# A change to a kernel

A Trainium2 kernel in raw Bass. Each change is traced through the code before it is run; then its result is given, and at the end why.

## The inputs

The reference program's inputs, by name, type and shape:

~~~text
x: float32 [2, 512, 128]
ctx_768: float32 [2, 154, 96]
L0_xattn_Wq: float32 [128, 128]
L0_xattn_bq: float32 [128]
L0_xattn_Wk: float32 [96, 128]
L0_xattn_bk: float32 [128]
L0_xattn_Wv: float32 [96, 128]
L0_xattn_bv: float32 [128]
L0_xattn_Wo: float32 [128, 128]
L0_xattn_bo: float32 [128]
L0_ffn_w_gate: int32 [384, 128]
L0_ffn_w_up: int32 [384, 128]
L0_ffn_w_down: int32 [128, 384]
L1_xattn_W_d2v: float32 [128, 96]
L1_xattn_b_d2v: float32 [128]
L1_xattn_W_img: float32 [128, 128]
L1_xattn_b_img: float32 [128]
L1_xattn_W_txt: float32 [128, 128]
L1_xattn_b_txt: float32 [128]
L1_xattn_W_att0: float32 [64, 128]
L1_xattn_b_att0: float32 [64]
L1_xattn_W_att1: float32 [64, 128]
L1_xattn_b_att1: float32 [64]
L1_xattn_W_f1: float32 [512, 256]
L1_xattn_b_f1: float32 [512]
L1_xattn_W_f2: float32 [128, 512]
L1_xattn_b_f2: float32 [128]
L1_ffn_sim_matrix: float32 [128, 16]
L1_ffn_gates: float32 [16]
L1_ffn_q_proj: float32 [16, 128, 128]
L1_ffn_k_proj: float32 [16, 128, 128]
L1_ffn_v_proj: float32 [16, 128, 128]
L1_ffn_o_proj: float32 [16, 128, 128]
~~~

## The kernel

This version passes the check below. Parts that the changes do not touch are left out, as marked.

~~~python
from contextlib import ExitStack
import concourse.bass as bass
from concourse import mybir
F32 = mybir.dt.float32
BF16 = mybir.dt.bfloat16
F32R = mybir.dt.float32r
I32 = mybir.dt.int32
ALU = mybir.AluOpType
ACT = mybir.ActivationFunctionType
AX = mybir.AxisListType
EPS_LN = 1e-5
CLAMP = 10000.0
MAGIC = 12582912.0
NEG = -1.0e30
R = 128
def build(nc, x, ctx_kv, Wq, bq, Wk, bk, Wv, bv, Wo, bo, w_gate, w_up, w_down,
          W_d2v, b_d2v, W_img, b_img, W_txt, b_txt, W_att0, b_att0, W_att1, b_att1,
          W_f1, b_f1, W_f2, b_f2, sim_matrix, gates, q_proj, k_proj, v_proj, o_proj, out):
    B, T, C = x.shape
    NK, CK = ctx_kv.shape[1:]
    NT = B * T // R
    TB = T // R
# ... lines 23 to 25 left out
    NG = H // HG
# ... lines 27 to 34 left out
    HC = w_gate.shape[0] // R
    FC = W_f1.shape[0] // R
    E = sim_matrix.shape[1]
    HA = W_att0.shape[0]
# ... lines 39 to 41 left out
    with ExitStack() as stack:
        def sb(name, shape, dt=F32):
            return stack.enter_context(nc.sbuf_tensor(name, shape, dt))
        early = ExitStack()
        def eb(name, shape, dt=F32):
            return early.enter_context(nc.sbuf_tensor(name, shape, dt))
        attn_only = ExitStack()
        def ab(name, shape, dt=F32):
            return attn_only.enter_context(nc.sbuf_tensor(name, shape, dt))
        sems = {}
        def S(name):
            if name not in sems:
                sems[name] = stack.enter_context(nc.semaphore(name))
            return sems[name]
        def low_ready(m):
            if m < 2 * E:
                return S("xlo"), m + 1
            if m % 2:
                return S("xlo_gpsimd"), (m - 2 * E + 1) // 2
            return S("xlo"), 2 * E + (m - 2 * E) // 2 + 1
# ... lines 62 to 67 stand in the diff
        headmask = sb("headmask", [R, HG])
        causal = sb("causal", [R, R])
        down16 = sb("down16", [R, E])
        half = sb("half", [R, NT])
        X = sb("X", [R, NT, C])
        XN = sb("XN", [R, NT, C])
        XNT = sb("XNT", [R, NT * R])
# ... lines 75 to 79 left out
        SEL = sb("SEL", [96, E, R], BF16)
# ... lines 81 to 102 left out
        CM = eb("CM", [R, B, CK])
        CT = eb("CT", [KT, B, CK])
        ctxT = eb("ctxT", [CK, B, NK])
        ctxTail = eb("ctxTail", [CK, B, HG, KP])
        Wq_s = eb("Wq_s", [R, C])
        Wk_s = eb("Wk_s", [CK, C])
        Wv_s = eb("Wv_s", [CK, C])
        Wo_s = eb("Wo_s", [R, C])
        cols = eb("cols", [R, 8])
        bfc = eb("bfc", [R, FC])
        rows_b = eb("rows_b", [R, 3, C])
        WGi = eb("WGi", [R, 3, HC, C], I32)
        WGf = eb("WGf", [R, 3, HC, C])
        SG = eb("SG", [R, 2, T])
        HH = eb("HH", [R, HC, T])
        WGT = eb("WGT", [R, 3, HC, R])
        WL = [eb("WL0", [R, CK]), eb("WL1", [R, C]), eb("WL2", [R, C]), eb("WL3", [R, C]), eb("WL4", [R, C]),
              eb("WL5", [R, FC * 2 * C]), eb("WL6", [R, FC * R])]
# ... lines 121 to 128 stand in the diff
        amax = eb("amax", [R, 6])
        grow = eb("grow", [1, 6])
        isc = eb("isc", [R, 6])
        rinv = eb("rinv", [R, 6])
        osc = eb("osc", [R, 8])
        rounded = eb("rounded", [R, NC])
        QC = eb("QC", [CK, NC], BF16)
        VIS = eb("VIS", [R, NC])
        QV = eb("QV", [R, NC], BF16)
        IMG = eb("IMG", [R, NC])
        QI = eb("QI", [R, NC], BF16)
        KA = [eb(f"KA{l}", [R, B, NK]) for l in range(2)]
        KKm = [eb(f"KKm{l}", [R, B, R]) for l in range(2)]
# ... lines 142 to 147 stand in the diff
        f1b = eb("f1b", [R, FC, B])
        QT = WGf[:, :, :, :].rearrange("p a k c -> p (a k c)")[:, 0:NT * R]
        QTh = ab("QTh", [R, NT * R], F32R)
        QTl = ab("QTl", [R, NT * R], F32R)
# ... lines 152 to 171 left out
        QH = eb("QH", [R, FC, NT * R], BF16)
        HT = eb("HT", [R, FC, NT * R])
# ... lines 174 to 204 left out
        def _(sp):
            for b in range(B):
                sp.dma_start(X[:, b * TB:(b + 1) * TB, :], x[b].rearrange("(i p) c -> p i c", p=R)).then_inc(S("ld_x"), 16)
# ... lines 208 to 212 left out
            for k, v in enumerate((bq, bk)):
# ... lines 214 to 217 left out
            for k, v in enumerate((b_d2v, b_img, b_txt)):
                sp.dma_start(cols[:, 2 + k:3 + k], v.rearrange("(p o) -> p o", o=1)).then_inc(S("ld_bl"), 16)
            for k, v in enumerate((b_att0, b_att1)):
# ... lines 221 to 226 left out
            sp.dma_start(sigg[:, :], gates.rearrange("(o c) -> o c", o=1).to_broadcast([R, E])).then_inc(S("ld_sim"), 16)
# ... lines 228 to 235 left out
            for b in range(B):
                sp.wait_ge(S("out_ready"), b + 1)
                sp.dma_start(out[b].rearrange("(i p) c -> p i c", p=R), X[:, b * TB:(b + 1) * TB, :]).then_inc(S("st_out"), 16)
            sp.wait_ge(S("st_out"), 16 * B)
        @block.gpsimd
        def _(pool):
            chain = [0]
            def link(ins):
                chain[0] += 1
                ins.then_inc(S("p_chain"), 1)
                pool.wait_ge(S("p_chain"), chain[0])
            pool.memset(ident[:, :], 0.0).then_inc(S("p_chain"), 1)
            pool.memset(ones[:, :], 1.0).then_inc(S("p_chain"), 1)
# ... lines 249 to 252 left out
            link(pool.affine_select(out=ident[:, :], in_=ident[:, :], compare_op=ALU.not_equal, fill=1.0, base=0,
                                    pattern=[[-1, R]], channel_multiplier=1))
            pool.tensor_copy(identb[:, :], ident[:, :]).then_inc(S("consts"), 1)
# ... lines 256 to 265 left out
            def rsqrt(dst, src, tmp, eps, ready, done, k, n):
                pool.wait_ge(ready, k)
                link(pool.tensor_scalar(tmp, src, 1.0, eps, ALU.mult, ALU.add))
                pool.tensor_tensor(dst, tmp, half[0:n, 0:1].to_broadcast(list(dst.shape)) if dst.shape[1] > NT else
                                   half[0:n, 0:dst.shape[1]], ALU.pow).then_inc(done, 1)
            def ln_batch(stage, b):
                sl = slice(b * TB, (b + 1) * TB)
                rsqrt(rstd[:, sl], mv[:, sl, 1], vare[:, sl], EPS_LN, S(f"ln{stage}_var"), S(f"ln{stage}_rstd"), b + 1, R)
            def ln_rstd(stage):
                for b in range(B):
                    ln_batch(stage, b)
# ... lines 277 to 283 left out
            for k in range(3):
                part = SEL[32 * k:32 * k + 32, :, :]
                link(pool.affine_select(out=part, in_=part, compare_op=ALU.not_equal, fill=1.0, base=0,
# ... lines 287 to 290 left out
            for n in range(NT * NG):
# ... lines 292 to 294 left out
                if n == 1:
                    pool.wait_ge(S("ld_wo"), 32)
                    pool.tensor_tensor(XB[:, :, :], X[:, :, :], rows_b[:, 1, :].unsqueeze(1).to_broadcast([R, NT, C]), ALU.add).then_inc(S("xb"), 1)
                if n in (3, 5, 7, 9):
                    spread_keys(1, (n - 3) // 2)
                if n == NG * TB + 8:
                    ln_batch(2, 0)
# ... lines 302 to 304 left out
                link(pool.tensor_tensor(simr[:, k:k + NT], SIM2[:, k:k + NT], half[:, :], ALU.pow))
            pool.tensor_tensor(SIMN[:, :], SIM[:, :], simr[:, :], ALU.mult).then_inc(S("simn"), 1)
            ln_batch(2, 1)
            ln_rstd(3)
# ... lines 309 to 319 stand in the diff
                    pool.wait_ge(S("expert"), m - NX + 1)
# ... lines 321 to 327 stand in the diff
                pool.wait_ge(S("o_hi"), e // 4 + 1)
                pool.tensor_tensor(OEl[:, e:e + 4, :], OE[:, e:e + 4, :], OEh[:, e:e + 4, :].bitcast(F32), ALU.subtract).then_inc(S("o_lo"), 1)
            for m in range(2 * E + 1, 4 * E, 2):
# ... lines 331 to 336 stand in the diff
            last.then_inc(S("stack"), 1)
            act.dma_start(WL[5][:, :].rearrange("p (k c) -> p k c", k=FC), W_f1.rearrange("(k p) c -> p k c", p=R)).then_inc(S("ld_wl"), 16)
            act.dma_start(WL[6][:, :], W_f2).then_inc(S("ld_wl"), 16)
            for j, w in enumerate((W_d2v, W_img, W_txt)):
                act.dma_start(WL[j][:, :], w).then_inc(S("ld_wl"), 16)
            for j, w in enumerate((W_att0, W_att1)):
                for d in range(2):
                    act.dma_start(WL[3 + j][d * HA:(d + 1) * HA, :], w).then_inc(S("ld_wl"), 16)
            def magnitudes(js):
                act.wait_ge(S("ld_wl"), 16 * 9)
                for j in js:
                    last = act.activation(WLa[:, 0:WL[j].shape[1]], WL[j][:, :], ACT.Abs, accum_out=wsum[:, j:j + 1])
                    last.then_inc(S("wabs"), 1)
                    act.wait_ge(S("wabs"), js.index(j) + 1)
            def query_stack(b, g, k):
                act.wait_ge(S("q_stack"), NG * b + g + 1)
                act.activation(QS[:, g, b * T:(b + 1) * T], bank(k), ACT.Copy).then_inc(S("qs"), 1)
            act.wait_ge(S("keys"), 1)
            act.activation(KTh[:, :, :], KTs[:, :, :], ACT.Copy).then_inc(S("k_hi"), 1)
            for b in range(B):
                act.wait_ge(S("q"), b + 1)
                act.activation(QTh[:, b * T:(b + 1) * T], QT[:, b * T:(b + 1) * T], ACT.Copy).then_inc(S("q_hi"), 1)
                if b == 0:
                    for g in range(NG):
                        act.wait_ge(S("k_stack_ps"), g + 1)
                        act.activation(KS[:, g, :, :].rearrange("p b k -> p (b k)"), bank(g, NC), ACT.Copy).then_inc(S("k_stack"), 1)
# ... lines 363 to 368 left out
            for n in range(NT * NG + 2):
# ... lines 370 to 376 left out
                if n >= 1 and n - 1 < NT * NG:
# ... lines 378 to 380 left out
                        act.wait_ge(S("pv"), m - 1)
                    act.activation(PT0[:, m % 2, :], PS[:, 4:6, :].rearrange("p a b -> p (a b)")[:, 0:(HG + 1) * R],
                                   ACT.Copy).then_inc(S("probsT"), 1)
                if n == NT * NG - 1:
# ... lines 385 to 395 stand in the diff
                    if l:
                        act.wait_ge(S("p1_turned"), b + 1)
                    for i in range(TB):
                        t = b * TB + i
# ... lines 400 to 402 left out
                for b in range(B):
                    act.wait_ge(S("p1_turned"), 2 * l + b + 1)
                    act.activation(PX1[:, b * T:(b + 1) * T], bank(6 + b, rows=KT), ACT.Copy).then_inc(S("p1_tail"), 1)
            act.wait_ge(S("f1b"), 1)
            for n in range(B * FC):
                b, k = divmod(n, FC)
# ... lines 409 to 412 left out
            for n in range(B * FC):
                b, k = divmod(n, FC)
                if n % 3:
                    ht = HT[:, k, b * T:(b + 1) * T]
                    act.activation(ht, ht, ACT.Copy, scale=rinv[:, 5:6], bias=MAGIC).then_inc(S("h_rnd"), 1)
            def squares(b):
                for i in range(b * TB, (b + 1) * TB):
# ... lines 420 to 422 left out
                    act.activation(sq[:, :], XN[:, i, :], ACT.Square, accum_out=ssq[:, i:i + 1]).then_inc(S("ssq"), 1)
# ... lines 424 to 428 left out
            def high_part(m):
# ... lines 430 to 432 left out
                act.activation(XEh[:, m % NX, :], XE[:, m % NX, :], ACT.Copy).then_inc(S("xhi"), 1)
            def weight_high(e):
                act.activation(WEh[:, e, :, :], WE[:, e, :, :], ACT.Copy).then_inc(S("w_hi"), 1)
            def causal_scalar(b, t):
                k0 = 3 * b
                if 1 <= t < TB + 1:
# ... lines 439 to 443 left out
                    act.activation(PCT[:, n % 2, 0:(q + 1) * R], bank(k0 + 1, (q + 1) * R), ACT.Copy).then_inc(S("pcT"), 1)
# ... lines 445 to 451 left out
                if t == 0:
                    act.wait_ge(S("v_turned"), b + 1)
                    act.activation(VV[:, b * TB:(b + 1) * TB, :].rearrange("p i c -> p (i c)"), bank(k0 + 2), ACT.Copy).then_inc(S("vv"), 1)
# ... lines 455 to 458 left out
                weight_high(e)
            high_part(0)
            for m in range(4 * E):
# ... lines 462 to 470 stand in the diff
                if ph == 1 and e % 4 == 0:
                    act.activation(OEh[:, e:e + 4, :], OE[:, e:e + 4, :], ACT.Copy).then_inc(S("o_hi"), 1)
                if ph in (1, 2) and e == 0:
                    b = ph - 1
                    act.wait_ge(S("expert"), m)
                    act.activation(qkT[:, 0, b * T:(b + 1) * T], bank(3 * b), ACT.Copy).then_inc(S("qkv_out"), 1)
                    if b:
                        act.wait_ge(S("v_turned"), b)
                    act.activation(VC[:, :], bank(3 * b + 2), ACT.Copy).then_inc(S("qkv_out"), 1)
                if ph in (1, 2) and 1 <= e <= TB + 4:
                    causal_scalar(ph - 1, e - 1)
                if ph == 3 and e == 0:
                    act.wait_ge(S("expert"), m)
                    act.activation(OC[:, :], bank(0), ACT.Copy).then_inc(S("oc"), 1)
            act.wait_ge(S("expert"), 4 * E)
            act.wait_ge(S("oc_turned"), 1)
            act.activation(OC[:, :], bank(1), ACT.Copy).then_inc(S("oc"), 1)
        @block.tensor
        def _(pe):
            def turn(dst, src, n=R, idn=ident):
                return pe.transpose(dst, src, idn[0:n, 0:n])
            def ln_turn_batch(stage, b, k):
                for i in range(TB):
                    t = b * TB + i
                    pe.wait_ge(S(f"ln{stage}_xn"), t + 1)
                    last = turn(bank(k, R, i * R), XN[:, t, :])
                last.then_inc(S(f"ln{stage}_T"), 1)
            def ln_turn(stage, banks):
                for b in range(B):
                    ln_turn_batch(stage, b, banks[b])
            pe.wait_ge(S("consts"), 3)
            pe.wait_ge(S("ld_ctx"), 32)
            for b in range(B):
                turn(bank(0, KM, b * NK, CK), CM[:, b, :])
                last = turn(bank(0, KT, b * NK + KM, CK), CT[:, b, :], KT)
            last.then_inc(S("ctxT_ps"), 1)
            ln_turn(1, [1, 2])
# ... lines 508 to 514 left out
            for b in range(B):
                pe.wait_ge(S("ln1_XT"), b + 1)
                pe.matmul(bank(6 + b), Wq_s[:, :], XNT[:, b * T:(b + 1) * T], start=True, stop=True).then_inc(S("q_ps"), 1)
# ... lines 518 to 537 left out
            def scores(n):
                i, g = divmod(n, NG)
# ... lines 540 to 562 left out
            def pv(n):
                i, g = divmod(n, NG)
# ... lines 565 to 584 left out
            def turn_weights_a():
# ... lines 586 to 588 left out
                for m in range(3):
                    for k in range(HC):
                        last = turn(bank(m, R, k * R), WGf[:, m, k, :])
                last.then_inc(S("wgT_ps"), 1)
                for j in range(5):
                    o = WL[j].shape[1]
                    last = turn(bview(3, R, j * R, o), WQb[j][:, 0:o], R, identb)
                last.then_inc(S("wterT_ps"), 1)
            def turn_weights_b():
                pe.wait_ge(S("wgT"), 3)
                for k in range(FC * 2):
                    turn(bview(0, R, k * R), WQb[5][:, k * R:(k + 1) * R], R, identb)
                for k in range(FC):
                    last = turn(bview(1, R, k * R), WQb[6][:, k * R:(k + 1) * R], R, identb)
                last.then_inc(S("wterT_ps"), 1)
            def bview(k, n, off, rows=R):
                return bank(k).bitcast(BF16)[0:rows, off:off + n]
            def column_turn(k):
# ... lines 607 to 616 stand in the diff
            def context_step(t):
                if t in (3, 6):
                    column_turn(t // 3)
                if t in (4, 7):
                    spread(t // 3)
                if t == 2:
                    pe.wait_ge(S("qx0"), 1)
                    pe.wait_ge(S("x1"), NT)
                    pe.matmul(bank(7, NC), WQT[0][:, :], QC[:, :], start=True, stop=True).then_inc(S("bn0"), 1)
                if t == 5:
                    pe.wait_ge(S("qx1"), 1)
                    pe.matmul(bank(7, NC), WQT[1][:, :], QV[:, :], start=True, stop=True).then_inc(S("bn1"), 1)
                if t == 8:
                    pe.wait_ge(S("qx2"), 1)
                    for l in range(2):
                        pe.matmul(bank(7 - l, NC), WQT[3 + l][:, :], QI[:, :], start=True, stop=True).then_inc(S("bn_kv"), 1)
                if t == 9:
                    pe.wait_ge(S("ka"), 2)
                    for l in range(2):
                        for b in range(B):
                            turn(bank(6, R, (2 * l + b) * R), KA[l][:, b, 0:KM])
                            last = turn(bank(7, R, (2 * l + b) * R, KT), KA[l][:, b, KM:NK])
                    last.then_inc(S("kk_ps"), 1)
            def ffn_step(b, t):
                if t == 0:
                    if b:
                        pe.wait_ge(S("ln2_XT"), b)
                    else:
                        pe.wait_ge(S("probsT"), NT * NG)
                    for i in range(TB):
                        pe.wait_ge(S("ln2_xn"), b * TB + i + 1)
                        last = turn(bank(4, R, i * R), XN[:, b * TB + i, :])
                    last.then_inc(S("ln2_T"), 1)
                elif t <= HC:
                    k = t - 1
                    n = b * HC + k
                    if t == 1:
                        pe.wait_ge(S("ln2_XT"), b + 1)
                    if n == 0:
                        pe.wait_ge(S("wterT"), 3)
                    if n >= 2:
                        pe.wait_ge(S("hid"), n - 1)
                    for m in range(2):
                        last = pe.matmul(bank(2 * (n % 2) + m), WGT[:, m, k, :], XNT[:, b * T:(b + 1) * T], start=True, stop=True)
                    last.then_inc(S("gate"), 1)
                else:
                    if b:
                        pe.wait_ge(S("x2"), b)
                    pe.wait_ge(S("hid"), (b + 1) * HC)
                    for i in range(TB):
                        for k in range(HC):
                            last = pe.matmul(bank(5, C, i * R), HH[:, k, i * R:(i + 1) * R], WGT[:, 2, k, :], start=k == 0, stop=k == HC - 1)
                    last.then_inc(S("ffn"), 1)
            for n in range(NT * NG + 8):
                if n < NT * NG:
                    scores(n)
                if n == 2:
                    pe.wait_ge(S("wabs"), 7)
                    pe.wait_ge(S("sim2"), 1)
                    pe.matmul(bank(7, 7), ones[:, :], wsum[:, :], start=True, stop=True)
                    pe.matmul(bank(7, E, R), ones[:, :], SIM2[:, :], start=True, stop=True).then_inc(S("sums_ps"), 1)
# ... lines 678 to 690 left out
                    project((n - 11) // NG)
                if n == NT * NG + 3:
                    turn_weights_b()
                if n == NT * NG + 4:
# ... lines 695 to 710 stand in the diff
                    pe.wait_ge(S("fused"), 2 * l + b + 1)
                    for i in range(TB):
                        last = pe.matmul(bank(2 * b + i // 2, NK, (i % 2) * NK), FT[:, (b * TB + i) * R:(b * TB + i + 1) * R], KA[l][:, b, :],
                                         start=True, stop=True)
# ... lines 715 to 729 left out
            for k in range(FC):
                last = pe.matmul(bank(5, B, k * B), WQT[5][:, 2 * k + 1, :], QA[:, :], start=True, stop=True)
            last.then_inc(S("bn_avg"), 1)
            for n in range(B * FC):
                b, k = divmod(n, FC)
# ... lines 735 to 737 left out
                pe.matmul(bank(n % 4), WQT[5][:, 2 * k, :], QX[:, b * T:(b + 1) * T], start=True, stop=True).then_inc(S("h_sum"), 1)
            spread_max(5)
            for i in range(NT):
                if i % TB == 0:
                    pe.wait_ge(S("qh"), FC * (i // TB + 1))
                for k in range(FC):
                    last = pe.matmul(bank(4 * (i // TB), C, (i % TB) * R), QH[:, k, i * R:(i + 1) * R], WQT[6][:, k, :], start=k == 0, stop=k == FC - 1)
                if i % TB == TB - 1:
                    last.then_inc(S("bn_f2"), 1)
            def gate_logits(b):
                pe.wait_ge(S("simn"), 1)
                pe.wait_ge(S("ln4_XT"), b + 1)
                for i in range(TB):
                    t = b * TB + i
                    last = pe.matmul(bank(7 - 3 * b, E, i * E), XNT[:, t * R:(t + 1) * R], SIMN[:, :], start=True, stop=True)
# ... lines 753 to 758 left out
            ln_turn_batch(4, 0, 2)
# ... lines 760 to 770 left out
            def expert(m):
                ph, e = divmod(m, E)
# ... lines 773 to 824 left out
                    last.then_inc(S("aoT_ps"), 1)
            turn_gates(0)
            pe.wait_ge(S("rwT"), 1)
            for m in range(3):
# ... lines 829 to 837 stand in the diff
                if m == E - 3:
                    pe.wait_ge(S("rwT"), 2)
                if m + 3 < 4 * E:
                    weights_row(m + 3)
# ... lines 842 to 848 left out
        def _(v):
            chain = [0]
            def link(ins):
                chain[0] += 1
                ins.then_inc(S("v_chain"), 1)
                v.wait_ge(S("v_chain"), chain[0])
            def ln_stats(stage, i):
                link(v.bn_stats(stats[:, i, :], X[:, i, :]))
                a = v.bn_aggr(mv[:, i, :], stats[:, i, :])
                if i % TB == TB - 1:
                    a.then_inc(S(f"ln{stage}_var"), 1)
                else:
                    link(a)
            def ln_stats_batch(stage, b):
                tiles = range(b * TB, (b + 1) * TB)
                for i in tiles:
                    last = v.bn_stats(stats[:, i, :], X[:, i, :])
# ... lines 866 to 868 left out
                last.then_inc(S(f"ln{stage}_var"), 1)
            def ln_norm(stage, i):
                v.wait_ge(S(f"ln{stage}_rstd"), i // TB + 1)
                v.tensor_scalar(XN[:, i, :], X[:, i, :], mv[:, i, 0:1], rstd[:, i:i + 1], ALU.subtract, ALU.mult)\
                    .then_inc(S(f"ln{stage}_xn"), 1)
            def ln_out(stage, b, k):
                v.wait_ge(S(f"ln{stage}_T"), b + 1)
                v.tensor_copy(XNT[:, b * T:(b + 1) * T], bank(k)).then_inc(S(f"ln{stage}_XT"), 1)
# ... lines 877 to 888 left out
            cps = bank(0, NC, 0, CK).rearrange("p (b k) -> p b k", b=B)
            v.tensor_copy(ctxT[:, :, :], cps).then_inc(S("ctxT"), 1)
            for b in range(B):
                v.tensor_copy(ctxTail[:, b, :, 0:KT], cps[:, b, KM:NK].unsqueeze(1).to_broadcast([CK, HG, KT])).then_inc(S("ctxT"), 1)
            for b in range(B):
                for i in range(b * TB, (b + 1) * TB):
                    ln_norm(1, i)
            for b in range(B):
                ln_out(1, b, 1 + b)
# ... lines 898 to 924 left out
            def mean_magnitudes():
                v.wait_ge(S("sums_ps"), 1)
                for j in range(7):
                    last = v.tensor_scalar(wsc[:, j:j + 1], bank(7, 1, j), 1.0 / (R * WL[j].shape[1]), 1e-5, ALU.mult, ALU.max)
# ... lines 929 to 939 left out
            def row_max(n):
                v.wait_ge(S("clipped"), n + 1)
                v.tensor_reduce(mx[:, n % NS, :], SCL[:, n % NS, :, :], AX.X, ALU.max).then_inc(S("rowmax"), 1)
# ... lines 943 to 954 left out
            def add_residual(i):
# ... lines 956 to 958 left out
                v.tensor_tensor(X[:, i, :], bank(7, C, R), XB[:, i, :], ALU.add).then_inc(S("x1"), 1)
                v.wait_ge(S("x1"), i + 1)
                ln_stats(2, i)
            pieces = [(j, c, min(c + 2 * R, WL[j].shape[1])) for j in range(7) for c in range(0, WL[j].shape[1], 2 * R)]
            def ternary(k):
                j, c0, c1 = pieces[k]
                link(v.tensor_scalar(WLt[:, 0:c1 - c0], WL[j][:, c0:c1], wth[:, 1, j:j + 1], None, ALU.is_lt))
                v.scalar_tensor_tensor(WQb[j][:, c0:c1], WL[j][:, c0:c1], wth[:, 0, j:j + 1], WLt[:, 0:c1 - c0],
                                       ALU.is_gt, ALU.subtract).then_inc(S("wter"), 1)
                v.wait_ge(S("wter"), k + 1)
            cT = ctxT[:, :, :].rearrange("p b k -> p (b k)")
            def context_largest():
                link(v.memset(amax[:, :], 0.0))
# ... lines 972 to 981 stand in the diff
                link(v.tensor_scalar(tmp, src, rinv[0:src.shape[0], k:k + 1], MAGIC, ALU.mult, ALU.add))
                v.tensor_scalar(dst, tmp, MAGIC, 127.0, ALU.subtract, ALU.min).then_inc(done, 1)
            def context_step(t):
                if t in (3, 6):
                    largest(t // 3)
                if t == 1:
                    step_size(0)
                    quantise(QC[:, :], cT, rounded[0:CK, 0:NC], 0, S("qx0"))
                    link(v.tensor_tensor(osc[:, 0:1], isc[:, 0:1], wsc[:, 0:1], ALU.mult))
                if t == 2:
                    v.wait_ge(S("bn0"), 1)
                    link(v.tensor_scalar(VIS[:, :], bank(7, NC), osc[:, 0:1], cols[:, 2:3], ALU.mult, ALU.add))
                    v.tensor_reduce(amax[:, 1:2], VIS[:, :], AX.X, ALU.max, apply_absolute_value=True).then_inc(S("amax"), 1)
                if t == 4:
                    step_size(1)
                    quantise(QV[:, :], VIS[:, :], rounded[:, 0:NC], 1, S("qx1"))
                    link(v.tensor_tensor(osc[:, 1:2], isc[:, 1:2], wsc[:, 1:2], ALU.mult))
                if t == 5:
                    v.wait_ge(S("bn1"), 1)
                    link(v.tensor_scalar(IMG[:, :], bank(7, NC), osc[:, 1:2], cols[:, 3:4], ALU.mult, ALU.add))
                    v.tensor_reduce(amax[:, 2:3], IMG[:, :], AX.X, ALU.max, apply_absolute_value=True).then_inc(S("amax"), 1)
                    link(v.tensor_reduce(avg[:, :], IMG[:, :].rearrange("p (b k) -> p b k", b=B), AX.X, ALU.add))
                    link(v.tensor_scalar(avg[:, :], avg[:, :], 1.0 / NK, None, ALU.mult))
                if t == 7:
                    step_size(2)
                    quantise(QI[:, :], IMG[:, :], rounded[:, 0:NC], 2, S("qx2"))
                    for l in range(2):
                        link(v.tensor_tensor(osc[:, 3 + l:4 + l], isc[:, 2:3], wsc[:, 3 + l:4 + l], ALU.mult))
                if t == 8:
                    for l in range(2):
                        v.wait_ge(S("bn_kv"), l + 1)
                        v.tensor_scalar(KA[l][:, :, :].rearrange("p b k -> p (b k)"), bank(7 - l, NC), osc[:, 3 + l:4 + l],
                                        cols[:, 5 + l:6 + l], ALU.mult, ALU.add).then_inc(S("ka"), 1)
                if t == 9:
                    v.wait_ge(S("kk_ps"), 1)
                    for l in range(2):
                        v.tensor_copy(KKm[l][:, :, :].rearrange("p b c -> p (b c)"), bank(6, B * R, 2 * l * R))
                        v.tensor_copy(KKt[l][:, :, :].rearrange("p b c -> p (b c)"), bank(7, B * R, 2 * l * R, KT)).then_inc(S("kk"), 1)
            def ffn_weights():
# ... lines 1021 to 1043 stand in the diff
                    if b:
                        v.wait_ge(S("ffn"), b)
                    v.tensor_tensor(HH[:, k, :], SG[:, n % 2, :], bank(2 * (n % 2) + 1), ALU.mult).then_inc(S("hid"), 1)
                else:
                    v.wait_ge(S("ffn"), b + 1)
                    xb = X[:, b * TB:(b + 1) * TB, :].rearrange("p i c -> p (i c)")
                    v.tensor_tensor(xb, xb, bank(5), ALU.add).then_inc(S("x2"), 1)
                    v.wait_ge(S("x2"), b + 1)
                    ln_stats_batch(3, b)
# ... lines 1053 to 1055 left out
            for n in range(NT * NG + 8):
# ... lines 1057 to 1071 left out
                    mean_magnitudes()
                if n == 5:
                    largest(0)
                if n == 7:
# ... lines 1076 to 1086 stand in the diff
                    ternary(2 * (n // 4 - 1) + n % 4 - 1)
                if NG * TB + 11 <= n < NG * TB + 11 + TB:
# ... lines 1089 to 1106 stand in the diff
            v.wait_ge(S("ln3_XT"), 2)
            for b in range(B):
                sl = slice(b * T, (b + 1) * T)
                quantise(QX[:, sl], XNT[:, sl], RND[:, sl], 3, S("qx3"))
# ... lines 1111 to 1113 left out
            for l in range(2):
                for b in range(B):
                    tb = slice(b * TB, (b + 1) * TB)
                    v.wait_ge(S("s1"), 2 * l + b + 1)
                    link(v.tensor_reduce(mx1[:, tb], PS[:, 2 * b:2 * b + 2, 0:2 * NK].rearrange("p a (i k) -> p a i k", i=2), AX.X, ALU.max))
# ... lines 1119 to 1128 left out
                for b in range(B):
# ... lines 1130 to 1132 left out
                    if l:
                        v.wait_ge(S("fused"), 2 * (l + 1) + b + 1)
                        v.tensor_reduce(avga[:, 1 + b:2 + b], ft, AX.X, ALU.max, apply_absolute_value=True)
            link(v.tensor_reduce(avga[:, 0:1], avg[:, :], AX.X, ALU.max, apply_absolute_value=True))
            v.tensor_reduce(amax[:, 4:5], avga[:, :], AX.X, ALU.max).then_inc(S("amax"), 1)
            largest(4)
            step_size(4)
            link(v.tensor_tensor(osc[:, 5:6], isc[:, 4:5], wsc[:, 5:6], ALU.mult))
# ... lines 1141 to 1145 left out
            for k in range(FC):
                last = v.tensor_scalar(f1b[:, k, :], bank(5, B, k * B), osc[:, 5:6], bfc[:, k:k + 1], ALU.mult, ALU.add)
            last.then_inc(S("f1b"), 1)
            for n in range(B * FC):
                b, k = divmod(n, FC)
                v.wait_ge(S("h"), n + 1)
                last = v.tensor_reduce(hmx[:, n:n + 1], HT[:, k, b * T:(b + 1) * T], AX.X, ALU.max)
            link(last)
            v.tensor_reduce(amax[:, 5:6], hmx[:, :], AX.X, ALU.max).then_inc(S("amax"), 1)
            largest(5)
            step_size(5)
            link(v.tensor_tensor(osc[:, 6:7], isc[:, 5:6], wsc[:, 6:7], ALU.mult))
            def take_hidden(b):
                for k in range(FC):
                    n = b * FC + k
# ... lines 1161 to 1166 left out
            def add_hidden(b):
                v.wait_ge(S("bn_f2"), b + 1)
                sl = slice(b * TB, (b + 1) * TB)
                link(v.scalar_tensor_tensor(X[:, sl, :].rearrange("p i c -> p (i c)"), bank(4 * b), osc[:, 6:7],
# ... lines 1171 to 1175 left out
            def gates(b, part):
# ... lines 1177 to 1179 left out
                if part == 0:
                    add_hidden(b)
                if part == 1:
                    for i in range(b * TB, (b + 1) * TB):
                        ln_norm(4, i)
                if part == 2:
                    ln_out(4, b, 2 + b)
                if part == 3:
# ... lines 1188 to 1192 left out
                    link(v.tensor_reduce(r1[:, tb], LG[:, tb, :], AX.X, ALU.max))
                if part == 4:
# ... lines 1195 to 1197 left out
                if part in (4, 6):
                    src, dst = (LG, fb) if part == 4 else (g2, msk)
                    if part == 6:
                        link(v.tensor_reduce(r1[:, tb], g2[:, tb, :], AX.X, ALU.max))
                    link(v.tensor_tensor(g1[:, tb, :], src[:, tb, :], wide(r1), ALU.is_ge))
                    link(v.tensor_tensor(g1[:, tb, :], g1[:, tb, :], down16[:, :].unsqueeze(1).to_broadcast([R, TB, E]), ALU.mult))
                if part in (5, 7):
                    dst = fb if part == 5 else msk
                    link(v.tensor_reduce(rn[:, tb], g1[:, tb, :], AX.X, ALU.max))
                    link(v.tensor_tensor(dst[:, tb, :], g1[:, tb, :], wide(rn), ALU.is_ge))
                if part == 5:
                    link(v.scalar_tensor_tensor(g2[:, tb, :], fb[:, tb, :], NEG, LG[:, tb, :], ALU.mult, ALU.add))
                if part == 8:
# ... lines 1211 to 1213 left out
                if part == 9:
                    v.wait_ge(S("gexp"), b + 1)
                    link(v.tensor_tensor(g3[:, tb, :], g3[:, tb, :], msk[:, tb, :], ALU.mult))
                    link(v.tensor_reduce(r2[:, tb], g3[:, tb, :], AX.X, ALU.add))
                    link(v.reciprocal(r1[:, tb], r2[:, tb]))
                    link(v.tensor_tensor(RW[:, tb, :], g3[:, tb, :], wide(r1), ALU.mult))
                if part == 10:
# ... lines 1221 to 1223 left out
                    link(v.tensor_copy(rws[1], g1[:, tb, :]))
                    v.tensor_tensor(rws[2], g1[:, tb, :], rws[1], ALU.subtract).then_inc(S("rw_parts"), 1)
                if part == 11:
                    v.wait_ge(S("rwT_ps"), b + 1)
# ... lines 1228 to 1233 stand in the diff
                src = XNT if ph < 2 else AOT
                v.wait_ge(S("wrow"), m + 1)
                if ph >= 2 and m % E == 0:
                    v.wait_ge(S("aoT"), b + 1)
# ... lines 1238 to 1247 left out
            def causal_vector(b, t):
# ... lines 1249 to 1254 left out
                if t < TB:
# ... lines 1256 to 1259 left out
                    link(v.tensor_reduce(cmx[:, n:n + 1], bank(k0, (t + 1) * R), AX.X, ALU.max))
# ... lines 1261 to 1264 left out
            def add_out(b):
                v.wait_ge(S("oc_turned"), b + 1)
                xb = X[:, b * TB:(b + 1) * TB, :].rearrange("p i c -> p (i c)")
# ... lines 1268 to 1270 left out
            low_part(0)
            for m in range(4 * E):
                ph, e = divmod(m, E)
                if m + 2 < 4 * E:
# ... lines 1275 to 1282 stand in the diff
                if ph in (1, 2) and 1 <= e <= TB + 4:
                    causal_vector(ph - 1, e - 1)
                if ph == 3 and e == 2:
                    add_out(0)
# ... lines 1287 to 1293 left out
def kernel(**inputs):
# ... lines 1295 to 1300 left out
    for name in _INS:
        a = _np.ascontiguousarray(inputs[name])
        arrays[f"in_{name}"] = a
        args.append(nc.dram_tensor(f"in_{name}", a.shape, _mybir.dt.from_np(a.dtype), kind="ExternalInput").ap())
    shape = tuple(inputs['x'].shape)
    args.append(nc.dram_tensor("out_0", shape, _mybir.dt.float32, kind="ExternalOutput").ap())
# ... lines 1307 to 1309 left out
~~~

## The check

Each version is built for the chip and then run in the instruction-level simulator with its race detector on. The run must end, and the outputs must be finite and agree with the reference within bounds. A version can fail by a data race, a semaphore race, a deadlock, NaN or inf, wrong values, a read of memory that it has not written, or a refusal by the build. The simulator fills memory that was never written with NaN and refuses most reads of bytes that still belong to an earlier tile.

## Change 1, to the kernel above

~~~diff
--- before.py
+++ after.py
@@ -62,6 +62,7 @@
         PS = stack.enter_context(nc.psum_tensor("PS", [R, 8, 512], F32))
         def bank(k, n=512, off=0, rows=R):
             return PS[0:rows, k, off:off + n]
+        max_bank = [7, 6, 6, 2, 6, 6]
         ident = sb("ident", [R, R])
         identb = sb("identb", [R, R], BF16)
         ones = sb("ones", [R, R])
@@ -121,8 +122,8 @@
         WQb = [eb(f"WQb{j}", list(WL[j].shape), BF16) for j in range(7)]
         WLt = eb("WLt", [R, FC * 2 * C], BF16)
         WLa = WLt
-        WQT = [eb("WQT0", [CK, R], BF16), eb("WQT1", [R, R], BF16), eb("WQT2", [R, R], BF16), eb("WQT3", [R, R], BF16),
-               eb("WQT4", [R, R], BF16), eb("WQT5", [R, FC * 2, R], BF16), eb("WQT6", [R, FC, R], BF16)]
+        WQTs = eb("WQTs", [R, 4, R], BF16)
+        WQT = [eb("WQT0", [CK, R], BF16)] + [WQTs[:, j, :] for j in range(4)] + [eb("WQT5", [R, FC * 2, R], BF16), eb("WQT6", [R, FC, R], BF16)]
         wsum = eb("wsum", [R, 7])
         wsc = eb("wsc", [R, 7])
         wth = eb("wth", [R, 2, 7])
@@ -142,6 +143,7 @@
         KKt = [eb(f"KKt{l}", [KT, B, R]) for l in range(2)]
         avg = eb("avg", [R, B])
         avga = eb("avga", [R, 1 + B])
+        xmx = eb("xmx", [R, B])
         hmx = eb("hmx", [R, B * FC])
         avgr = eb("avgr", [R, B])
         QA = eb("QA", [R, B], BF16)
@@ -309,11 +311,11 @@
             pool.wait_ge(S("ld_bl"), 16 * 9)
             pool.wait_ge(S("x2"), B)
             pool.tensor_tensor(XB[:, :, :], X[:, :, :], rows_b[:, 2, :].unsqueeze(1).to_broadcast([R, NT, C]), ALU.add).then_inc(S("xb"), 1)
-            def ln4_roots(b):
+            def row_roots(b):
                 sl = slice(b * TB, (b + 1) * TB)
-                ln_batch(4, b)
                 rsqrt(rn[:, sl], ssq[:, sl], vare[:, sl], 1e-12, S("ssq"), S("rn"), TB * (b + 1), R)
-            ln4_roots(0)
+            ln_batch(4, 0)
+            row_roots(0)
             def low_part(m):
                 pool.wait_ge(S("xhi"), m + 1)
                 if m >= NX:
@@ -321,7 +323,9 @@
                 pool.tensor_tensor(XEl[:, m % NX, :], XE[:, m % NX, :], XEh[:, m % NX, :].bitcast(F32), ALU.subtract).then_inc(S("xlo_gpsimd"), 1)
             for e in range(E):
                 if e == 2:
-                    ln4_roots(1)
+                    ln_batch(4, 1)
+                if e == 6:
+                    row_roots(1)
                 pool.wait_ge(S("w_hi"), e + 1)
                 pool.tensor_tensor(WEl[:, e, :, :], WE[:, e, :, :], WEh[:, e, :, :].bitcast(F32), ALU.subtract).then_inc(S("w_lo"), 1)
             for e in range(0, E, 4):
@@ -331,6 +335,8 @@
                 low_part(m)
         @block.scalar
         def _(act):
+            def bview(k, n, off, rows=R):
+                return bank(k).bitcast(BF16)[0:rows, off:off + n]
             act.wait_ge(S("consts"), 1)
             for k, keep in enumerate((1, 1, 0, 0, 1, 1, 0, 1, 0, 1)):
                 last = act.activation(STACK[:, :, k, :], ident[:, :].rearrange("p (g q) -> p g q", g=NG), ACT.Copy, scale=float(keep))
@@ -385,11 +391,25 @@
                     act.wait_ge(S("wgT_ps"), 1)
                     for m in range(3):
                         act.activation(WGT[:, m, :, :].rearrange("p k c -> p (k c)"), bank(m, HC * R), ACT.Copy).then_inc(S("wgT"), 1)
+                    act.wait_ge(S("wterT_ps"), 1)
+                    act.activation(WQT[0][:, :], bview(3, R, 0, CK), ACT.Copy)
+                    act.activation(WQTs[:, :, :].rearrange("p j c -> p (j c)"), bview(3, 4 * R, R), ACT.Copy).then_inc(S("wterT"), 1)
+            def take_tokens(stage, b, k):
+                act.wait_ge(S(f"ln{stage}_T"), b + 1)
+                act.activation(XNT[:, b * T:(b + 1) * T], bank(k), ACT.Copy).then_inc(S(f"ln{stage}_XT"), 1)
+            take_tokens(2, 0, 4)
+            act.wait_ge(S("wterT_ps"), 2)
+            act.activation(WQT[5][:, :, :].rearrange("p k c -> p (k c)"), bview(0, FC * 2 * R, 0), ACT.Copy).then_inc(S("wterT"), 1)
+            act.activation(WQT[6][:, :, :].rearrange("p k c -> p (k c)"), bview(1, FC * R, 0), ACT.Copy).then_inc(S("wterT"), 1)
             for n in range(B * HC):
                 act.wait_ge(S("gate"), n + 1)
                 if n >= 2:
                     act.wait_ge(S("hid"), n - 1)
                 act.activation(SG[:, n % 2, :], bank(2 * (n % 2)), ACT.Silu).then_inc(S("silu"), 1)
+                if n == HC - 1:
+                    take_tokens(2, 1, 4)
+            take_tokens(3, 0, 4)
+            take_tokens(3, 1, 5)
             for l in range(2):
                 for b in range(B):
                     act.wait_ge(S("nm1"), 2 * l + b + 1)
@@ -462,9 +482,9 @@
                 ph, e = divmod(m, E)
                 if m + 1 < 4 * E:
                     high_part(m + 1)
-                if m == 1:
+                if m == 3:
                     squares(1)
-                if m == 5:
+                if m == 7:
                     gate_exponentials(1)
                 if ph == 0 and e + 2 < E:
                     weight_high(e + 2)
@@ -607,10 +627,10 @@
                 pe.wait_ge(S("amax"), k + 1)
                 if k == 0:
                     pe.wait_ge(S("sim_sum"), 1)
-                pe.transpose(bank(6 + (k == 0), R, 0, 1), amax[:, k:k + 1], ident[:, :]).then_inc(S("mxT"), 1)
+                pe.transpose(bank(max_bank[k], R, 0, 1), amax[:, k:k + 1], ident[:, :]).then_inc(S("mxT"), 1)
             def spread(k):
                 pe.wait_ge(S("mxr"), k + 1)
-                pe.matmul(bank(6 + (k == 0), 1), ones[0:1, :], grow[0:1, k:k + 1], start=True, stop=True).then_inc(S("mxb"), 1)
+                pe.matmul(bank(max_bank[k], 1), ones[0:1, :], grow[0:1, k:k + 1], start=True, stop=True).then_inc(S("mxb"), 1)
             def spread_max(k):
                 column_turn(k)
                 spread(k)
@@ -695,16 +715,19 @@
                     ffn_step(0, 0)
                 if n == NT * NG + 6:
                     ffn_step(0, 1)
-            for t in range(2, 2 * (HC + 2)):
-                ffn_step(*divmod(t, HC + 2))
-                context_step(t)
-            pe.wait_ge(S("kk"), 2)
-            ln_turn(3, [0, 1])
+            for c, step in enumerate(((0, 2), (0, 3), (1, 0), (1, 1), (0, 4), (1, 2), (1, 3), (1, 4))):
+                ffn_step(*step)
+                context_step(c + 2)
+                if step == (1, 3):
+                    ln_turn_batch(3, 0, 4)
+            pe.wait_ge(S("x2"), B)
+            ln_turn_batch(3, 1, 5)
             spread_max(3)
             for b in range(B):
                 pe.wait_ge(S("qx3"), b + 1)
                 if b == 0:
                     pe.wait_ge(S("ln3_XT"), 2)
+                    pe.wait_ge(S("kk"), 2)
                 pe.matmul(bank(4 + b), WQT[2][:, :], QX[:, b * T:(b + 1) * T], start=True, stop=True).then_inc(S("bn_txt"), 1)
             for l in range(2):
                 for b in range(B):
@@ -829,9 +852,9 @@
                 weights_row(m)
             for m in range(4 * E):
                 ph, e = divmod(m, E)
-                if m == 2:
+                if m == 3:
                     ln_turn_batch(4, 1, 3)
-                if m == 4:
+                if m == 5:
                     gate_logits(1)
                 if m == 12:
                     turn_gates(1)
@@ -972,10 +995,10 @@
                 v.tensor_reduce(amax[0:CK, 0:1], cT, AX.X, ALU.max, apply_absolute_value=True).then_inc(S("amax"), 1)
             def largest(k):
                 v.wait_ge(S("mxT"), k + 1)
-                v.tensor_reduce(grow[0:1, k:k + 1], bank(6 + (k == 0), R, 0, 1), AX.X, ALU.max).then_inc(S("mxr"), 1)
+                v.tensor_reduce(grow[0:1, k:k + 1], bank(max_bank[k], R, 0, 1), AX.X, ALU.max).then_inc(S("mxr"), 1)
             def step_size(k):
                 v.wait_ge(S("mxb"), k + 1)
-                link(v.tensor_scalar(isc[:, k:k + 1], bank(6 + (k == 0), 1), 1e-8, 1.0 / 127.0, ALU.max, ALU.mult))
+                link(v.tensor_scalar(isc[:, k:k + 1], bank(max_bank[k], 1), 1e-8, 1.0 / 127.0, ALU.max, ALU.mult))
                 v.reciprocal(rinv[:, k:k + 1], isc[:, k:k + 1]).then_inc(S("sc"), 1)
                 v.wait_ge(S("sc"), k + 1)
             def quantise(dst, src, tmp, k, done):
@@ -1021,23 +1044,8 @@
                 v.wait_ge(S("ld_ffn"), 48)
                 v.tensor_scalar(WGf[:, :, :, :].rearrange("p a k c -> p (a k c)"), WGi[:, :, :, :].rearrange("p a k c -> p (a k c)"),
                                 1.0 / 127.0, None, ALU.mult).then_inc(S("wg_f"), 1)
-            def bview(k, n, off, rows=R):
-                return bank(k).bitcast(BF16)[0:rows, off:off + n]
-            def take_ternary_a():
-                v.wait_ge(S("wterT_ps"), 1)
-                for j in range(5):
-                    o = WL[j].shape[1]
-                    last = v.tensor_copy(WQT[j][:, :], bview(3, R, j * R, o))
-                last.then_inc(S("wterT"), 1)
-            def take_ternary_b():
-                v.wait_ge(S("wterT_ps"), 2)
-                v.tensor_copy(WQT[5][:, :, :].rearrange("p k c -> p (k c)"), bview(0, FC * 2 * R, 0)).then_inc(S("wterT"), 1)
-                v.tensor_copy(WQT[6][:, :, :].rearrange("p k c -> p (k c)"), bview(1, FC * R, 0)).then_inc(S("wterT"), 1)
             def ffn_step(b, t):
-                if t == 0:
-                    v.wait_ge(S("ln2_T"), b + 1)
-                    v.tensor_copy(XNT[:, b * T:(b + 1) * T], bank(4)).then_inc(S("ln2_XT"), 1)
-                elif t <= HC:
+                if t <= HC:
                     k = t - 1
                     n = b * HC + k
                     v.wait_ge(S("silu"), n + 1)
@@ -1076,11 +1084,6 @@
                     context_step(1)
                 if n == NT * NG - 3:
                     ffn_weights()
-                if n == NT * NG + 3:
-                    take_ternary_a()
-                if n == NT * NG + 4:
-                    take_ternary_b()
-                    ffn_step(0, 0)
                 if n == NT * NG + 7:
                     ffn_step(0, 1)
                 if n >= 5 and n % 4 in (1, 2) and 2 * (n // 4 - 1) + n % 4 - 1 < len(pieces):
@@ -1089,18 +1092,32 @@
                     ln_norm(2, n - NG * TB - 11)
             for i in range(TB, NT):
                 ln_norm(2, i)
-            for t in range(2, 2 * (HC + 2)):
-                ffn_step(*divmod(t, HC + 2))
-                context_step(t)
+            for step in (2, 3):
+                ffn_step(0, step)
+                context_step(step)
+            context_step(4)
+            context_step(5)
+            ffn_step(0, 4)
+            context_step(6)
+            ffn_step(1, 1)
+            context_step(7)
+            ffn_step(1, 2)
+            context_step(8)
+            for i in range(TB):
+                ln_norm(3, i)
+            ffn_step(1, 3)
+            v.wait_ge(S("ln3_xn"), TB)
+            v.tensor_reduce(xmx[:, 0:1], XN[:, 0:TB, :].rearrange("p i c -> p (i c)"), AX.X, ALU.max, apply_absolute_value=True)
+            ffn_step(1, 4)
             v.wait_ge(S("gate_exp"), 1)
             link(v.tensor_scalar(sigg[:, :], sigg[:, :], 1.0, None, ALU.add))
             link(v.reciprocal(sigg[:, :], sigg[:, :]))
-            for i in range(NT):
+            for i in range(TB, NT):
                 ln_norm(3, i)
             v.wait_ge(S("ln3_xn"), NT)
-            v.tensor_reduce(amax[:, 3:4], XN[:, :, :].rearrange("p i c -> p (i c)"), AX.X, ALU.max, apply_absolute_value=True).then_inc(S("amax"), 1)
-            for b in range(B):
-                ln_out(3, b, b)
+            link(v.tensor_reduce(xmx[:, 1:2], XN[:, TB:NT, :].rearrange("p i c -> p (i c)"), AX.X, ALU.max, apply_absolute_value=True))
+            v.tensor_reduce(amax[:, 3:4], xmx[:, :], AX.X, ALU.max).then_inc(S("amax"), 1)
+            context_step(9)
             largest(3)
             step_size(3)
             link(v.tensor_tensor(osc[:, 2:3], isc[:, 3:4], wsc[:, 2:3], ALU.mult))
@@ -1228,6 +1245,7 @@
                     v.tensor_copy(RWT[:, b * T:(b + 1) * T], bank(6 - b).bitcast(BF16)[0:96, 0:T]).then_inc(S("rwT"), 1)
             for part in range(12):
                 gates(0, part)
+            beside = [(0,), (1,), (), (2,), (), (3,), (4,), (5,), (6,), (7, 8), (9,), (10,), (11,), (), (), ()]
             def weigh(m):
                 ph = m // E
                 b = ph % 2
@@ -1275,8 +1293,8 @@
                     weigh(m + 2)
                 if m + 1 < 4 * E:
                     low_part(m + 1)
-                if m < 12:
-                    gates(1, m)
+                for part in beside[m] if m < E else ():
+                    gates(1, part)
                 if ph in (1, 2) and e == 0:
                     v.wait_ge(S("expert"), m)
                     v.tensor_copy(qkT[:, 1, (ph - 1) * T:ph * T], bank(3 * (ph - 1) + 1)).then_inc(S("qkv_out"), 1)
~~~

### Trace

**Step 1. Hunks in order.**
- `max_bank = [7, 6, 6, 2, 6, 6]`: only k=3 moves, from bank 6 to bank 2.
- `WQT1..4` become slices of `WQTs [R,4,R]`; `xmx [R,B]` is new.
- Pool: `ln4_roots` splits into `ln_batch(4,1)` at e=2 and `row_roots(1)` at e=6.
- Scalar: gets `bview`, the ternary copies (`wterT`), and `take_tokens` for stages 2 and 3 (`ln2_XT`, `ln3_XT`). `squares(1)` moves to m=3, `gate_exponentials(1)` to m=7.
- Tensor: new FFN order, stage 3 turned into banks 4 and 5, `kk` wait moved later, `ln_turn_batch(4,1,3)` at m=3, `gate_logits(1)` at m=5.
- Vector: loses those copies, gets a new FFN/context order, a two-part maximum in `xmx`, and `beside` for `gates(1, part)`.

The step list implies HC=3. B=2, and `beside` has 16 entries for E=16.

**Step 2. Ternary weights.** The turns write `bview(3, R, j*R, o)`. Scalar reads columns 0..R on CK rows into `WQT[0]`, then R..5R on R rows into `WQTs`. Slice j-1 holds matrix j, so the list still has seven entries in order. Those are 2-byte PSUM reads at even offsets with an SBUF output, which are legal. Does the first copy need its own increment? ScalarE is a strict FIFO, and `last.then_inc(S("stack"), 1)` after a loop relies on the same thing. `wterT` totals 1+2=3, matching `pe.wait_ge(S("wterT"), 3)` at n=0, which also guards the rewriting of banks 0 to 3. `wterT_ps` 1 comes from the same function as `wgT_ps`, with no wait between them, so the extra Scalar wait adds no cycle.

**Step 3. Vector's removed waits.** Gone are `wterT_ps` 1 and 2, `ln2_T` 1 and 2, and `ln3_T` 1 and 2. `ln2_T` protected XN against overwriting. Stage 3 now writes XN[0:4] before `ffn_step(1,3)`. By then Vector has waited on `silu` and `ffn` 1, both downstream of the stage 2 turns for batch 0. XN[4:8] is written after `ffn` 2, and tensor had issued the batch 1 turns earlier. PE matmuls complete in program order, so both writes are ordered.

**Step 4. XNT and bank 4.** `take_tokens(2,0,4)` waits for `ln2_T` 1; the old XNT readers (the q matmuls) precede those turns on tensor. `ffn_step(1,0)` waits for `ln2_XT` 1 before rewriting bank 4. `ffn_step(1,1)` waits for `ln2_XT` 2, so `ln_turn_batch(3,0,4)` finds bank 4 read out. `take_tokens(3,0,4)` overwrites XNT[0:T] after turns that follow every batch 0 gate matmul. Bank 5 holds the batch 1 FFN until `pe.wait_ge(S("x2"), B)`, then receives batch 1. Vector's quantise reads XNT after `v.wait_ge(S("ln3_XT"), 2)`. The `bn_txt` matmuls into banks 4 and 5 wait for the same count.

**Step 5. Do the new FFN orders deadlock?**
- Tensor: (0,2) c2, (0,3) c3, (1,0) c4, (1,1) c5, (0,4) c6, (1,2) c7, (1,3) c8, turn 3/0, (1,4) c9.
- Vector: (0,2) c2, (0,3) c3, c4, c5, (0,4), c6, (1,1), c7, (1,2), c8, norms, (1,3), max, (1,4).
- c3: `amax` 2 comes from Vector c2. c4: `mxr` 2 comes from Vector c3.
- Tensor (1,1), n=3, needs `hid` 2 and `ln2_XT` 2. Scalar supplies the latter after silu 3, and Vector's c5 needs nothing later.
- Tensor (0,4) needs `hid` 3, supplied. Vector (0,4) gets `ffn` 1, so HH is overwritten by (1,1) only after it was read.
- Tensor (1,2) needs `hid` 3. Vector c7 then gets `mxb` 3. Tensor (1,3) needs `hid` 4, from Vector (1,1), issued before c7.
- Tensor c8 needs `qx2`, from Vector c7. The turn needs `ln3_xn` 4, given after c8 through Pool's `ln3_rstd` 1, which rests on `ln3_var` 1 from (0,4).
- Tensor (1,4) needs `x2` 1 and `hid` 6. Both arrive.

Silu n=3 waits for `hid` 2, and n=5 for `hid` 4. No cycle appears.

**Step 6. Maximum and bank 2.** The first `xmx` reduce carries no increment. Later linked Vector instructions are waited on before `xmx` is read, and the queue is FIFO; the `hmx` loop, where only the last is linked, has the same form. Both columns are written before `xmx[:, :]` is reduced, and the maximum of two absolute maxima is the same value. `amax` reaches 4 for `column_turn(3)`. Bank 2 was last read by silu n=5, covered by `hid` 6. Its new contents are read before `qx3`, which tensor awaits before the `s1` matmuls rewrite it. Meanwhile banks 6 and 7 hold the `kk` turns until c9 on Vector; `kk` 2 is awaited before `bn_txt`, so later use of bank 6 is clear. Vector c9 needs only tensor c9, which needs only `ka` 2.

**Step 7. Gates beside the experts.** All of 0..11 occur once, in order.
- Part 0 at m=0 gives `ln4_var` 2. Pool's `ln_batch(4,1)` at e=2 needs it. Part 1 at m=1 follows.
- Part 2 at m=3 waits for `ln4_T` 2, from tensor's m=3, placed ahead of `expert(3)`. Vector has by then supplied `weigh` up to 5.
- Part 3 at m=5 needs the logits from tensor's m=5, which need `ln4_XT` 2 from m=3. Its wait on `rn` is left out. Should it sit here, Pool reaches e=6 after `w_hi` 6, and Scalar's m=3 supplies both weight 5 and `squares(1)`. Scalar's m=3 needs `XE` 4, weighed at Vector's m=2. That closes.
- `gate_exponentials(1)` at m=7 has hidden inputs. Formerly at m=5 they could come from parts up to 5 only, since Vector's m=6 needs Scalar's `high_part(7)`. Now parts up to 5 are done by m=7, the same set.

**Step 8. Does a hidden read in the exponentials race with part 6?** Formerly part 6 followed `low_part(7)`, whose `xhi` 8 came after the exponentials. Now part 6 at m=8 follows `low_part(9)`, whose `xhi` 10 comes from Scalar's m=8, after m=7. The order is kept. Part 9 at m=10 is behind it as well.

**Step 9. Late parts and banks.** Part 10 at m=11 feeds `turn_gates(1)` at m=12; part 11 at m=12 gives `rwT` 2, needed by tensor's m=13. Banks 3, 4 and 5 serve batch 1's turn, logits and gate turn, all inside phase 0. The printed copies show batch 0's q, k, v sums in banks 0 to 2. The expert body is left out.

**Step 10. Names and space.** Vector's `bview` is gone; printed Vector lines use `.bitcast(BF16)` directly, and the omitted ones cannot be checked. Storage grows by about one small `xmx`.

**Step 11. Forecast.** No fault was met. The riskiest new access is Scalar's overwriting of XNT and reading of bank 4 for stage 3, closed by `ln3_T`, `ln2_XT` 2 and `ln3_XT` 2. Residual doubt lies in hidden gate waits. The version is expected to pass.

Verdict before the run: it passes the check (chance of passing: 83 in 100).

### Result

The version passed the check.

## Why change 1 passed

A near version failed with a data race:

~~~text
PsumBankConflict: PSUM bank conflict (core 0): PE WRITE(PS) and the earlier DVE READ(PS) both use PSUM bank 6, partitions 0-31, and nothing orders them: the earlier instruction is DVE instruction #288 and engine PE is only synchronized with DVE instructions through #285.
Prior Instruction I-3298 : DVE TensorCopy out=[dt.float32@KKm1_set:[[256, 128], [1, 256]]] in=[dt.float32@PS_set+3328:[[4096, 128], [1, 256]]] 
[cut]
~~~

From that version to this one:

~~~diff
--- before.py
+++ after.py
@@ -63,4 +63,5 @@
         def bank(k, n=512, off=0, rows=R):
             return PS[0:rows, k, off:off + n]
+        max_bank = [7, 6, 6, 2, 6, 6]
         ident = sb("ident", [R, R])
         identb = sb("identb", [R, R], BF16)
@@ -627,8 +628,8 @@
                 if k == 0:
                     pe.wait_ge(S("sim_sum"), 1)
-                pe.transpose(bank(6 + (k == 0), R, 0, 1), amax[:, k:k + 1], ident[:, :]).then_inc(S("mxT"), 1)
+                pe.transpose(bank(max_bank[k], R, 0, 1), amax[:, k:k + 1], ident[:, :]).then_inc(S("mxT"), 1)
             def spread(k):
                 pe.wait_ge(S("mxr"), k + 1)
-                pe.matmul(bank(6 + (k == 0), 1), ones[0:1, :], grow[0:1, k:k + 1], start=True, stop=True).then_inc(S("mxb"), 1)
+                pe.matmul(bank(max_bank[k], 1), ones[0:1, :], grow[0:1, k:k + 1], start=True, stop=True).then_inc(S("mxb"), 1)
             def spread_max(k):
                 column_turn(k)
@@ -995,8 +996,8 @@
             def largest(k):
                 v.wait_ge(S("mxT"), k + 1)
-                v.tensor_reduce(grow[0:1, k:k + 1], bank(6 + (k == 0), R, 0, 1), AX.X, ALU.max).then_inc(S("mxr"), 1)
+                v.tensor_reduce(grow[0:1, k:k + 1], bank(max_bank[k], R, 0, 1), AX.X, ALU.max).then_inc(S("mxr"), 1)
             def step_size(k):
                 v.wait_ge(S("mxb"), k + 1)
-                link(v.tensor_scalar(isc[:, k:k + 1], bank(6 + (k == 0), 1), 1e-8, 1.0 / 127.0, ALU.max, ALU.mult))
+                link(v.tensor_scalar(isc[:, k:k + 1], bank(max_bank[k], 1), 1e-8, 1.0 / 127.0, ALU.max, ALU.mult))
                 v.reciprocal(rinv[:, k:k + 1], isc[:, k:k + 1]).then_inc(S("sc"), 1)
                 v.wait_ge(S("sc"), k + 1)
~~~

The tightest place is the fourth maximum. Vector now runs `context_step(9)` after the `amax` increment for k=3 and before `largest(3)`. Tensor's `column_turn(3)` waits only for `amax` 4, and `pe.wait_ge(S("kk"), 2)` now stands after `spread_max(3)`. The transpose can therefore run while Vector copies the `kk` turns out of banks 6 and 7.

`max_bank = [7, 6, 6, 2, 6, 6]` sends it to bank 2. That bank's last reader, Silu n=5, lies behind `hid` 6, which `ffn_step(1, 4)` awaits. Its next writers are the `s1` matmuls, issued after the `qx3` waits, and `qx3` follows `step_size(3)`.

The near version used `bank(6 + (k == 0), R, 0, 1)`, which is bank 6. Its message has PE synchronised through DVE #285, while DVE #288 copies bank 6 into `KKm1`. Counting back, #285 is likely the `amax` reduce. The PE write is likely the transpose, since `spread(3)` waits for `mxr` 4, behind the copies.

In the kernel before the change, `pe.wait_ge(S("kk"), 2)` stood before `ln_turn(3, [0, 1])` and protected bank 6. Vector's `context_step(9)` also came before the `amax` increment for k=3, so the wait for `amax` 4 covered the copies as well; the change took away both orderings. The deciding rule comes from the PSUM skill page and the message: two engines must be ordered by bank and quadrant, even for reads against writes.

The trace in hindsight. The forecast was right. Step 6 decided it: it found bank 2's last reader behind `hid` 6, its contents read before `qx3`, and banks 6 and 7 held until Vector's c9. It did not say that k=3 left in bank 6 would race, although it recorded both facts. Step 11 ranked the XNT and bank 4 accesses as riskiest; the near run points to the bank chosen for k=3. Steps 7 and 8 rest partly on left-out waits in `gates` and `gate_exponentials`, step 9 on the left-out expert body, and step 10 on omitted uses of `bview`. The pass settles those doubts for the simulator only; the chip was not run.

To carry over. When a semaphore wait is moved later past a PSUM write, or a read is moved behind the increment that used to cover it, list the reads that were ordered and check the bank of each write now free to run beside them. If the write was moved to another bank, check that bank's last reader and next writer.
